# A change to a kernel

A Trainium2 kernel in raw Bass. Each change is traced through the code before it is run; then its result is given, and at the end why.

## The inputs

From the reference program:

~~~python
kernel_name = 'mk_adaln_d1_jaxref_r4_0b277d'
~~~

The reference program's inputs, by name, type and shape:

~~~text
L0_attn_x: float32 [2, 2048, 256]
L0_attn_W_q: float32 [256, 256]
L0_attn_b_q: float32 [256]
L0_attn_W_k: float32 [256, 256]
L0_attn_b_k: float32 [256]
L0_attn_W_v: float32 [256, 256]
L0_attn_b_v: float32 [256]
L0_attn_W_o: float32 [256, 256]
L0_attn_b_o: float32 [256]
L0_attn_W_s: float32 [256, 256]
L0_ffn_router_w: float32 [256, 8]
L0_ffn_router_b: float32 [8]
L0_ffn_w1: float32 [8, 256, 1024]
L0_ffn_b1: float32 [8, 1024]
L0_ffn_w2: float32 [8, 1024, 256]
L0_ffn_b2: float32 [8, 256]
L0_c: float32 [2, 256]
L0_wmod: float32 [256, 1536]
~~~

## The kernel

This version passes the check below. Parts that the changes do not touch are left out, as marked.

~~~python
from contextlib import ExitStack
import concourse.bass as bass
from concourse import mybir
F32 = mybir.dt.float32
BF16 = mybir.dt.bfloat16
F32R = mybir.dt.float32r
I32 = mybir.dt.int32
U32 = mybir.dt.uint32
ALU = mybir.AluOpType
ACT = mybir.ActivationFunctionType
AX = mybir.AxisListType
P = 128
NB = 2
# ... lines 14 to 21 left out
CH = 512
CT = CH // P
NCH = T // CH
EPS = 1e-5
SCALE = float(HD) ** -0.5
E = 8
FF = 1024
NF = FF // P
CAP = 512
CC = CAP // P
SPLIT = 3
SCORE_BANKS = 3
PIECES = 2
PAIRS_Q = (0, 0, 1)
PAIRS_K = (0, 1, 0)
KROWS = HD * len(PAIRS_Q)
MROWS = KROWS + PIECES
HALF = 64
NBUF = 3
PAD = 192
HALVES = 2
TH = T // HALVES
UNITS = G * HALVES
STEPS = UNITS * KT
STRIP = TH // 4
QT = TH // P
LEAD = 8
AHEAD = KT + LEAD
EARLY = 3
EARLY_GROUPS = 25
BLOCK = 3
DELAY = 2
UNIT_CHUNKS = 2 * KT
BLOCKS = -(-UNIT_CHUNKS // BLOCK)
FIRST_BLOCK = UNIT_CHUNKS - (BLOCKS - 1) * BLOCK
# ... lines 57 to 66 stand in the diff
        self.base, self.round, self.per, self.n = 0, 0, 0, 0
    def loop(self, reg, per):
        self.base += self.n
        self.round, self.per, self.n = reg, per, 0
    def end(self, rounds):
        assert self.n == self.per, (self.n, self.per)
        self.base += rounds * self.per
        self.round, self.per, self.n = 0, 0, 0
    def __call__(self, ins):
        ins.then_inc(self.sem, 1)
        self.n += 1
        self.engine.wait_ge(self.sem, self.base + self.round * self.per + self.n)
def adaln_moe_block(nc, x, w_q, b_q, w_k, b_k, w_v, b_v, w_o, b_o, w_s, router_w, router_b,
                    w1, b1, w2, b2, c, w_mod, out):
    ctx = ExitStack()
    with ctx:
        ctx.enter_context(nc.allow_non_contiguous_dma("small columns of biases"))
        def sb(name, shape, dt=F32):
            return ctx.enter_context(nc.sbuf_tensor(name, shape, dt))
        def sem(name):
            return ctx.enter_context(nc.semaphore(name))
        q_parts = nc.dram_tensor("q_parts", (PIECES, D, NB * T + PAD), F32, kind="Internal").ap()
        k_parts = nc.dram_tensor("k_parts", (PIECES, D, NB * T + PAD), F32, kind="Internal").ap()
        m_dram = nc.dram_tensor("m_rows", (UNITS, PIECES, 2, CH), F32, kind="Internal").ap()
        r_dram = nc.dram_tensor("inverse_sums", (G // HG * HALVES, HG, TH), F32, kind="Internal").ap()
        o_dram = nc.dram_tensor("o_rows", (UNITS, P, STRIP), F32, kind="Internal").ap()
        h2_dram = nc.dram_tensor("h2_rows", (NB * T, D), F32, kind="Internal").ap()
        ps = ctx.enter_context(nc.psum_tensor("ps", [P, 8 * 512], F32))
        def bank(i, n=1):
            return ps[:, i * 512:(i + n) * 512]
        ident = sb("ident", [P, P])
        ident_bf = sb("ident_bf", [P, P], BF16)
        iota_i = sb("iota_i", [P, P], I32)
        mod_row = sb("mod_row", [P, NB, 4, D])
        mod_col = sb("mod_col", [P, 4, KD, NB])
# ... lines 102 to 117 left out
        pt = sb("pt", [P, PTS, TH])
# ... lines 119 to 131 left out
        h_t = [pt[:, 2 * i, :].rearrange("p (k t) -> p k t", k=KD) for i in range(2)]
# ... lines 133 to 136 left out
        def newton(v, link, y, var, root, tmp):
            link(v.reciprocal(y, root))
            link(v.tensor_tensor(tmp, y, y, ALU.mult))
            link(v.tensor_tensor(tmp, tmp, var, ALU.mult))
            link(v.tensor_scalar(tmp, tmp, -0.5, 1.5, ALU.mult, ALU.add))
            link(v.tensor_tensor(y, y, tmp, ALU.mult))
        passed = sem("passed")
        links = {}
        chunks = NB * NCH
        pairs = chunks // 2
# ... lines 147 to 172 left out
        def split_maxima(pool, g, u):
# ... lines 174 to 176 left out
            high, low = (m_parts[:, u % 2, i, :] for i in range(PIECES))
            g.tensor_copy(high.bitcast(F32R), rowmax_t[:]).then_inc(high_made, 1)
            pool.wait_ge(high_made, u + 1)
            g.tensor_tensor(low, rowmax_t[:], high, ALU.subtract).then_inc(parts_made, 1)
# ... lines 181 to 227 left out
        parts = [pt[:, i, :].rearrange("p (s t) -> p s t", s=PIECES) for i in (4, 5, 1, 3)]
# ... lines 229 to 244 left out
        for n in range(NCH + 1, chunks):
            GROUPS_OF[n] = ("u0", "u1", "u2", "u3", "t", "v0", "v1")
        scores_full, scores_out = sem("scores_full"), sem("scores_out")
        def group_at(n, place):
            if place not in GROUPS_OF.get(n, ()):
                return None
            return sum(len(GROUPS_OF[m]) for m in range(NCH, n)) + GROUPS_OF[n].index(place)
# ... lines 252 to 261 left out
        def project_sp(sp):
# ... lines 263 to 299 left out
            for n in range(chunks):
                if n == chunks - 1:
# ... lines 302 to 314 left out
        def project_pool(pool):
            nc.gpsimd.iota(iota_i[:], pattern=[[1, P]], base=P, channel_multiplier=-1).then_inc(iota_done, 1)
# ... lines 317 to 324 left out
            for n in range(NCH, chunks):
                pool.wait_ge(transposed, n - 1)
                for t in range(CT):
                    at = n * CT + t
                    last = nc.gpsimd.tensor_scalar(stage_a[:, n % 2, t * D:(t + 1) * D], x_all[:, at, :],
                                                   mv[:, at, 0:1], rstd[:, at:at + 1], ALU.subtract, ALU.mult)
                last.then_inc(xn_ready_b, 1)
            split_maxima(pool, nc.gpsimd, 0)
        def project_act(act):
# ... lines 334 to 341 left out
            nc.scalar.activation(c_t[:, 1], c_t[:, 0], ACT.Exp, scale=-1.0).then_inc(exp_c, 1)
# ... lines 343 to 351 left out
            def modulate(n):
# ... lines 353 to 355 left out
                for k in range(KD):
                    nc.scalar.activation(h_t[n % 2][:, k, :], bank(k), ACT.Identity,
                                         bias=mod_col[:, 0, k, n // NCH:n // NCH + 1],
                                         scale=mod_col[:, 1, k, n // NCH:n // NCH + 1]).then_inc(ht_ready, 1)
# ... lines 360 to 366 left out
            for n in range(chunks):
                for u in range(4):
# ... lines 369 to 371 left out
                    nc.scalar.activation(parts[u][:, 0].bitcast(F32R), unit_bank(n, u), ACT.Identity,
                                         bias=unit_bias(u)).then_inc(high_done, 1)
                if n < NB:
                    act.wait_ge(gates_full, n + 1)
                    nc.scalar.copy(mod_row[:, n].rearrange("p m d -> p (m d)"), bank(6, 2)).then_inc(gates_out, 1)
                if n + 1 < chunks:
# ... lines 378 to 382 left out
                if n == NCH:
                    act.wait_ge(rstd_ready, 1)
                    nc.scalar.activation(nwt[:, 1, 0:1], nwt[:, 1, 0:1], ACT.Exp, scale=0.0)
        def project_dve(dve):
# ... lines 387 to 392 left out
            def spread(j):
# ... lines 394 to 396 left out
                v.tensor_tensor(mean, half_mean[:, :, 0], half_mean[:, :, 1], ALU.add)
                v.tensor_tensor(tmp, half_mean[:, :, 0], half_mean[:, :, 1], ALU.subtract)
                link(v.tensor_tensor(var, half_sum[:, :, 0], half_sum[:, :, 1], ALU.add))
                v.tensor_scalar(mean, mean, 0.5, None, ALU.mult)
                v.tensor_tensor(tmp, tmp, tmp, ALU.mult)
                link(v.tensor_scalar(var, var, 1.0 / D, EPS, ALU.mult, ALU.add))
                v.scalar_tensor_tensor(var, tmp, 0.25, var, ALU.mult, ALU.add).then_inc(var_done, 1)
# ... lines 404 to 407 left out
            def normalise(n):
                if n > 1:
                    dve.wait_ge(transposed, n - 1)
                for t in range(CT):
                    at = n * CT + t
                    last = v.tensor_scalar(stage_a[:, n % 2, t * D:(t + 1) * D], x_all[:, at, :],
                                           mv[:, at, 0:1], rstd[:, at:at + 1], ALU.subtract, ALU.mult)
                last.then_inc(xn_ready, 1)
            def add_bias_v(n, half):
                dve.wait_ge(v_full, n * 2 + half + 1)
                at = n * CT + half * 2
                v.tensor_tensor(v_all[:, at:at + 2, :], v_bank(n, half).rearrange("p (t d) -> p t d", d=D),
                                bv_row[:].unsqueeze(1).broadcast_to([P, 2, D]), ALU.add).then_inc(v_out, 1)
            def reduce_at(n, place):
                m = group_at(n, place)
                if m is not None:
                    reduce_group(dve, v, m, first_slot)
            dve.wait_ge(iota_done, 1)
            v.tensor_scalar(ident[:], iota_i[:], float(P), None, ALU.is_equal).then_inc(ident_done, 1)
            v.tensor_scalar(ident_bf[:], iota_i[:], float(P), None, ALU.is_equal)
# ... lines 428 to 430 left out
            link(v.tensor_tensor(c_t[:, 1], c_t[:, 0], c_t[:, 2], ALU.mult))
            for k in range(KD):
                for b in range(NB):
                    last = v.tensor_copy(silu_b[:, k, b, :], c_t[:, 1, k, b:b + 1].to_broadcast([P, P]))
# ... lines 435 to 455 left out
            for n in range(chunks):
                for u in range(4):
                    reduce_at(n, f"u{u}")
                    dve.wait_ge(high_done, n * 4 + (u + 1))
                    v.scalar_tensor_tensor(parts[u][:, 1], unit_bank(n, u), unit_bias(u), parts[u][:, 0],
                                           ALU.add, ALU.subtract).then_inc(low_done, 1)
# ... lines 462 to 475 left out
                if n == 2:
# ... lines 477 to 479 left out
                    dve.sem_inc(rstd_ready, 1)
# ... lines 481 to 486 left out
        def scores(pe, s, half):
# ... lines 488 to 494 left out
            if n == 2:
                pe.wait_ge(low_done, chunks * 4 - 1)
# ... lines 497 to 501 left out
        def project_pe(pe):
            mm = nc.tensor.matmul
# ... lines 504 to 515 left out
            def unit(n, u):
# ... lines 517 to 520 left out
                for k in range(KD):
                    last = mm(unit_bank(n, u), w[:, k, (u % 2) * P:(u % 2 + 1) * P], h_t[n % 2][:, k, :],
                              start=k == 0, stop=k == KD - 1)
                last.then_inc(unit_full, 1)
            def values(n, half):
# ... lines 526 to 532 left out
                for t in range(2):
                    for k in range(KD):
                        tok = (half * 2 + t) * P
                        last = mm(v_bank(n, half)[:, t * D:(t + 1) * D], h_t[n % 2][:, k, tok:tok + P],
                                  wv_sb[:, k, :], start=k == 0, stop=k == KD - 1)
                last.then_inc(v_full, 1)
            def gates(b):
# ... lines 540 to 542 left out
                for half in range(2):
                    for k in range(KD):
                        last = mm(bank(6 + half), silu_b[:, k, b, :],
# ... lines 546 to 548 left out
            def columns(m, which, dst):
                for mt in range(KD):
                    for k in range(KD):
                        at = which * D + mt * P
                        last = mm(dst[:, (m * KD + mt) * NB:(m * KD + mt + 1) * NB], wmod_sb[:, k, at:at + P],
                                  c_t[:, 1, k, :], start=k == 0, stop=k == KD - 1)
                return last
            def group_after(n, place):
                m = group_at(n, place)
                if m is None:
# ... lines 559 to 574 left out
            for mt in range(KD):
                for m in range(KD):
                    mm(bank(2)[:, mt:mt + 1], ws_sb[:, m, mt * P:(mt + 1) * P], bq_col[:, m:m + 1],
# ... lines 578 to 583 left out
            for i in range(KD):
                for m in range(KD):
                    last = mm(bank(5)[:, i * D:(i + 1) * D], wqt[:, m, i * P:(i + 1) * P], ws_sb[:, m, :],
# ... lines 587 to 591 left out
            for n in range(chunks):
# ... lines 593 to 605 left out
                if n + 1 < chunks:
                    turn_chunk(n + 1)
                group_after(n, "t")
                for half in range(2):
                    if n == chunks - 1:
# ... lines 611 to 617 left out
        h2_c = pt[:, 0:4:2, :].rearrange("p s (t d) -> p s t d", d=D)
# ... lines 619 to 626 left out
        def take_w1_high(act, e):
            act.wait_ge(weights_in[e % 2], e // 2 * 32 + 32)
            nc.scalar.copy(w1_h[e % 2], w1_sb[e % 2]).then_inc(w1_high, 1)
# ... lines 630 to 645 left out
        def post_sp(sp, load_last_inverse):
            for n in range(chunks):
# ... lines 648 to 652 left out
            sp.wait_ge(out_stored, 16 * chunks)
        def post_act(act, take_last_output):
            def take_h2(n):
                act.wait_ge(h2_turned, n + 1)
                for k in range(KD):
                    nc.scalar.activation(h2_of(n)[:, k, :], turned_bank(k), ACT.Identity,
                                         bias=mod_col[:, 2, k, b_of(n)], scale=mod_col[:, 3, k, b_of(n)]).then_inc(h2t_ready, 1)
# ... lines 660 to 666 left out
            for n in range(chunks):
                if n + 1 < chunks:
                    root(n + 1)
                take_h2(n)
        def post_dve(dve, link, invert_first, invert_last):
            v = nc.vector
            def residual(n):
                par = n % 2
                for half in range(2):
                    dve.wait_ge(y_full, n * 2 + half + 1)
                    rows = xb[:, n * CT + half * 2:n * CT + half * 2 + 2, :]
                    v.tensor_tensor(rows, y_bank(half).rearrange("p (t d) -> p t d", d=D), rows, ALU.add).then_inc(y_out, 1)
# ... lines 679 to 687 left out
            def normalise_rows(n):
# ... lines 689 to 694 left out
                for t in range(CT):
                    last = v.tensor_scalar(xn2[:, par, t, :], xb[:, n * CT + t, :], mv[:, par * CT + t, 0:1],
                                           rstd2[:, par, t:t + 1], ALU.subtract, ALU.mult)
                last.then_inc(xn2_ready, 1)
            def take_logits(n):
                dve.wait_ge(l_full, n + 1)
                v.tensor_tensor(logits[:, n * CT:(n + 1) * CT, :],
                                logits_bank(n)[:, 0:CT * E].rearrange("p (t e) -> p t e", e=E),
                                rb_row[:].unsqueeze(1).broadcast_to([P, CT, E]), ALU.add).then_inc(l_out, 1)
# ... lines 704 to 707 left out
            for n in range(chunks):
                if n + 1 == 3:
                    invert_last()
                if n + 1 < chunks:
# ... lines 712 to 715 left out
            take_logits(chunks - 1)
# ... lines 717 to 732 left out
        def post_pe(pe):
# ... lines 734 to 753 left out
            for n in range(chunks):
                turn_h2(n)
                if n + 2 < chunks:
                    project_rows(pe, n + 2)
                route(n)
        with nc.Block() as block:
# ... lines 760 to 769 left out
            def chunks_of(block):
                u, b = divmod(block, BLOCKS)
                end = u * UNIT_CHUNKS + FIRST_BLOCK + b * BLOCK
                return range(end - (BLOCK if b else FIRST_BLOCK), end)
# ... lines 774 to 785 left out
            def normalise(g, k, f):
                part = ao[:, k, f * TH:(f + 1) * TH]
                return g.tensor_tensor(part, part, inv[:, f * TH:(f + 1) * TH], ALU.mult)
            @block.sync
            def _(sp):
                project_sp(sp)
                def load_next(g):
                    sp.wait_ge(scores_full, (g + 1) * HALVES * KT * 2)
                    if g == 0:
                        for w in range(4):
                            sp.wait_ge(stored[w], stored_by(w, chunks))
# ... lines 797 to 824 left out
                for u in range(UNITS):
# ... lines 826 to 831 left out
                    if u == 2:
                        sp.wait_ge(v_out, chunks * 2)
                        sp.wait_ge(low_done, chunks * 4)
# ... lines 835 to 855 left out
            def _(pool):
# ... lines 857 to 874 left out
                link.base = 3
                sign, size = (stage_b[:, j, 0:NB * D].rearrange("p (b d) -> p b d", b=NB) for j in range(2))
                for m in (0, 3):
                    gates = mod_row[:, :, m, :]
                    link(g.tensor_scalar(sign, gates, 0.0, 2.0, ALU.is_ge, ALU.mult))
                    link(g.tensor_scalar(sign, sign, -1.0, None, ALU.add))
                    link(g.tensor_tensor(size, gates, sign, ALU.mult))
                    link(g.tensor_scalar(size, size, 0.25, None, ALU.max))
                    link(g.tensor_tensor(gates, size, sign, ALU.mult))
                link(g.tensor_scalar(mod_row[:, :, 2, :], mod_row[:, :, 2, :], 1.0, None, ALU.add))
                for b in range(NB):
                    ga = mod_row[:, b, 0, :]
                    link(g.tensor_tensor(wog[:, b], wo_sb, ga.unsqueeze(1).broadcast_to([P, KD, D]), ALU.mult))
                    link(g.tensor_tensor(gbo[:, b, :], bo_row, ga, ALU.mult))
                link.base, link.n = link.base + link.n, 0
                for u in range(1, UNITS):
                    split_maxima(pool, g, u)
                    if 6 <= u < 6 + 2 * NB:
# ... lines 893 to 895 left out
                        g.tensor_tensor(xb[:, t:t + half, :], xb[:, t:t + half, :],
                                        gbo[:, b:b + 1, :].broadcast_to([P, half, D]), ALU.add).then_inc(xb_ready, 1)
# ... lines 898 to 905 left out
            def _(act):
                project_act(act)
                def take_output(u):
# ... lines 909 to 911 left out
                    nc.scalar.copy(o_sb[:, u % 2, :], acc).then_inc(acc_out, 1)
                for n in range(STEPS * 2):
# ... lines 914 to 916 left out
                    if half == 0 and s in (0, 2):
                        act.wait_ge(v_full, chunks * 2 - 2 + s)
                    if half == 0 and s in (1, 3, 4, 5):
                        w = (2, 3, 0, 1)[(1, 3, 4, 5).index(s)]
                        act.wait_ge(stored[w], stored_by(w, chunks))
# ... lines 922 to 924 left out
                    nc.scalar.activation(pt[:, s % PTS, half * CH:(half + 1) * CH], bank(n % SCORE_BANKS),
                                         ACT.Exp, scale=SCALE).then_inc(scores_out, 1)
# ... lines 927 to 946 left out
            def _(pe):
                project_pe(pe)
                mm = nc.tensor.matmul
                def next_group(n):
# ... lines 951 to 955 left out
                    if n == EARLY_GROUPS:
                        pe.wait_ge(low_done, chunks * 4)
                        pe.wait_ge(v_out, chunks * 2 - 1)
                    pe.wait_ge(groups_out, n - 1)
                    fill_group(pe, n, group_slot(n))
                def weigh(block):
                    u, b = divmod(block, BLOCKS)
                    h = u // HALVES
                    if b == 0:
                        pe.wait_ge(v_staged, h + 1)
                        pe.wait_ge(v_out, chunks * 2)
# ... lines 967 to 970 left out
                    for s in sorted({n // 2 for n in ready}):
                        kt = s % KT
                        halves = [n % 2 for n in ready if n // 2 == s]
                        first, many = halves[0], len(halves)
                        probs = pt[:, s % PTS, first * CH:(first + many) * CH].rearrange("p (h t) -> p h t", h=many)
                        for j in range(4):
                            last = mm(acc[32 * j:32 * (j + 1), first * QB:(first + many) * QB], v_st[:, h % NBUF, kt, :],
                                      probs[:, :, j * QB:(j + 1) * QB], start=kt == 0, stop=kt == KT - 1)
                    last.then_inc(pv_done, 1)
                next_group(EARLY_GROUPS)
                for s in range(1, EARLY):
                    for half in range(2):
                        scores(pe, s, half)
                blocks = UNITS * BLOCKS
                group, chunk = EARLY_GROUPS + 1, 2 * EARLY
                for block in range(DELAY, blocks):
                    weigh(block - DELAY)
                    b = block % BLOCKS
                    many = FIRST_BLOCK if b == DELAY else BLOCK
                    twice = b != DELAY and (b == 0 or b > DELAY and b % 2 == 1) or block == 2 * DELAY
                    for n in range(many):
                        if n == (0 if twice or b == DELAY else 1) and group < STEPS:
                            next_group(group)
                            group += 1
                        scores(pe, *divmod(chunk, 2))
                        chunk += 1
                    if twice and group < STEPS:
                        next_group(group)
                        group += 1
                    if block == blocks - DELAY:
                        project_rows(pe, 0)
                for block in range(blocks - DELAY, blocks):
                    weigh(block)
                post_pe(pe)
        with_x.close()
        with ExitStack() as s2:
# ... lines 1007 to 1020 stand in the diff
            below = sb2("below", [P, P], BF16)
            col_row = sb2("col_row", [P, P], BF16)
            masks2 = sb2("masks2", [P, 2, 2 * P], BF16)
            masks = sb2("masks", [P, 2, E, NT], BF16)
            restart = sb2("restart", [P, E, NT], BF16)
            run = sb2("run", [P, E, NT], BF16)
            ahead = sb2("ahead", [P, E, NT], BF16)
            n_gt = sb2("n_gt", [P, E], BF16)
            n_gt_f = sb2("n_gt_f", [P, E])
            need = sb2("need", [P, E])
            sel = sb2("sel", [P, E, NT], BF16)
            place_i = stage_b[:, 1, 0:E * NT].bitcast(I32).rearrange("p (e t) -> p e t", e=E)
            lane = sb2("lane", [P, E, NT], I32)
            quarter = sb2("quarter", [P, E, NT], I32)
            score_e = stage_b[:, 1, E * NT:2 * E * NT].rearrange("p (e t) -> p e t", e=E)
            value = sb2("value", [P, E, NT, 5], BF16)
            in_quarter = sb2("in_quarter", [P, NT, CC], BF16)
            placed = sb2("placed", [P, NT, 32], BF16)
            one_hot = stage_b[:, 0, :].bitcast(BF16).rearrange("p (s t d) -> p s t d", s=2, t=8)
            codes = sb2("codes", [P, CC])
            row_of = sb2("row_of", [P, CC])
            weights = sb2("weights", [P, 2, CC])
            weights_2 = sb2("weights_2", [P, 2, CC])
            list_t = sb2("list_t", [P, P])
            token_f = sb2("token_f", [P, CC])
            token = sb2("token", [P, E, CC], U32)
            gate = sb2("gate", [P, E, CC])
            second = sb2("second", [P, 2, E, CC])
            w1_l = sb2("w1_l", [P, 2, KD, FF], F32R)
            def take_w1_low(pool, e):
                pool.wait_ge(w1_high, e - PLAIN + 1)
# ... lines 1052 to 1057 stand in the diff
            with nc.Block() as block:
                @block.sync
                def _(sp):
                    for n in range(chunks):
                        sp.wait_ge(h2_ready, n * 2 + 2)
                        sp.dma_start(h2_rows[:, n * CT:(n + 1) * CT, :], h2_c[:, n % 2]).then_inc(h2_stored[n % 2], 16)
                    for par in range(2):
                        sp.wait_ge(h2_stored[par], 16 * pairs)
                @block.gpsimd
                def _(pool):
                    g = nc.gpsimd
                    g.memset(ones_bf[:], 1.0)
                    g.iota(col_row[:], pattern=[[1, P]], base=0, channel_multiplier=0, allow_small_or_imprecise_dtypes=True)
                    g.iota(value[:, :, :, 0], pattern=[[0, E], [0, NT]], base=0, channel_multiplier=1,
                           allow_small_or_imprecise_dtypes=True)
                    g.iota(value[:, :, :, 1], pattern=[[0, E], [1, NT]], base=0, channel_multiplier=0,
                           allow_small_or_imprecise_dtypes=True)
                    g.memset(restart[:], 1.0).then_inc(link_pool_sem, 1)
                    links["pool"].n += 1
                    pool.wait_ge(link_pool_sem, links["pool"].base + links["pool"].n)
                    g.memset(restart[:, :, 0:1], 0.0).then_inc(consts, 1)
                    g.iota(codes[:], pattern=[[P, CC]], base=TAKEN, channel_multiplier=0, allow_small_or_imprecise_dtypes=True)
                    g.memset(placed[:], 0.0)
                    link = links["pool"]
                    for strip in range(4):
                        link(g.iota(row_of[32 * strip:32 * (strip + 1), :], pattern=[[-5, CC]], base=0, channel_multiplier=1,
                                    allow_small_or_imprecise_dtypes=True))
                    g.tensor_scalar(weights[:, 0, :], row_of[:], 0.0, None, ALU.is_equal)
                    g.tensor_scalar(weights_2[:, 0, :], row_of[:], 1.0, float(P), ALU.is_equal, ALU.mult)
                    g.tensor_scalar(weights[:, 1, :], row_of[:], 2.0, None, ALU.is_ge)
                    link(g.tensor_scalar(weights_2[:, 1, :], row_of[:], 4.0, None, ALU.is_le))
                    g.tensor_tensor(weights[:, 0, :], weights[:, 0, :], weights_2[:, 0, :], ALU.add)
                    g.tensor_tensor(weights[:, 1, :], weights[:, 1, :], weights_2[:, 1, :], ALU.mult)
                    pool.wait_ge(score_done, 1)
                    link(g.tensor_copy(score_e[:], logits[:].rearrange("p t e -> p e t")))
                    for i in range(SPLIT):
                        link(g.tensor_copy(value[:, :, :, 2 + i], score_e[:]))
                        if i < SPLIT - 1:
                            link(g.tensor_tensor(score_e[:], score_e[:], value[:, :, :, 2 + i], ALU.subtract))
                @block.scalar
# ... lines 1098 to 1115 stand in the diff
                                    ALU.subtract).then_inc(exps_in, 1)
                    dve.wait_ge(exps_done, 1)
                    link(v.reduce_sum(peak[:], logits[:], AX.X))
# ... lines 1119 to 1152 stand in the diff
                        src = bank(2).bitcast(BF16)[:, m * 2 * P:(m + 1) * 2 * P].rearrange("p (t e) -> p e t", e=E)
                        last = v.tensor_copy(masks[:, m], src)
                    link(last)
                    gt, eq = masks[:, 0], masks[:, 1]
                    flat = lambda a: a.rearrange("p e t -> p (e t)")
                    def count_ahead(mask):
                        link(v.tensor_tensor_scan(flat(run[:]), flat(restart[:]), flat(mask), 0.0, ALU.mult, ALU.add))
                        v.tensor_tensor(ahead[:], run[:], mask, ALU.subtract).then_inc(prefix_in, 1)
                    link(v.reduce_sum(n_gt_f[:], gt, AX.X))
                    link(v.tensor_copy(n_gt[:], n_gt_f[:]))
                    dve.wait_ge(consts, 1)
                    count_ahead(eq)
                    dve.wait_ge(prefix_out, 1)
                    link(v.tensor_scalar(need[:], bank(3)[:, 0:E], -1.0, float(CAP), ALU.mult, ALU.add))
                    order = lambda b: b[:, 0:E * NT].rearrange("p (e t) -> p e t", e=E)
                    link(v.tensor_tensor(sel[:], order(bank(4)), need[:].unsqueeze(2).broadcast_to([P, E, NT]), ALU.is_lt))
                    link(v.tensor_tensor(sel[:], sel[:], eq, ALU.mult))
                    link(v.tensor_tensor(sel[:], sel[:], gt, ALU.add))
                    count_ahead(sel[:])
                    dve.wait_ge(prefix_out, 2)
                    place = bank(5)[:, 0:E * NT]
                    link(v.scalar_tensor_tensor(flat(place_i[:]), flat(sel[:]), float(TAKEN), place, ALU.mult, ALU.add))
                    v.tensor_scalar(lane[:], place_i[:], P - 1, None, ALU.bitwise_and)
                    link(v.tensor_scalar(quarter[:], place_i[:], 2 * TAKEN - P, None, ALU.bitwise_and))
                @block.tensor
                def _(pe):
                    mm = nc.tensor.matmul
                    def turn_rows(g):
                        n, half = divmod(g, 2)
                        if g > 1:
                            pe.wait_ge(h2_ready, g - 1)
                        for t in range(2):
                            for k in range(KD):
                                at = (half * 2 + t) * P
                                last = nc.tensor.transpose(bank(6 + half)[:, t * D + k * P:t * D + (k + 1) * P],
                                                           h2_of(n)[:, k, at:at + P], ident[:])
                        last.then_inc(rows_turned, 1)
                    turn_rows(0)
                    turn_rows(1)
                    pe.wait_ge(score_done, 1)
                    for i in range(2):
# ... lines 1194 to 1204 stand in the diff
                            at = (m * 2 + i) * P
                            last = nc.tensor.transpose(bank(2).bitcast(BF16)[:, at:at + P], masks2[:, m, i * P:(i + 1) * P], ident_bf[:])
                    last.then_inc(masks_turned, 1)
                    flat = lambda a: a.rearrange("p e t -> p (e t)")
                    for j, mask in enumerate((masks[:, 1], sel[:])):
                        pe.wait_ge(prefix_in, j + 1)
                        if j == 0:
                            pe.wait_ge(consts, 1)
                            mm(bank(3)[:, 0:E], ones_bf[:], n_gt[:], start=True, stop=True)
                        mm(bank(4 + j)[:, 0:E * NT], ones_bf[:], flat(ahead[:]), start=True, stop=False)
                        mm(bank(4 + j)[:, 0:E * NT], below[:], flat(mask), start=False, stop=True).then_inc(prefix_out, 1)
            gather_at = sb2("gather_at", [P, 2, CC], U32)
            scatter_at = sb2("scatter_at", [P, 2, CC], U32)
            gb_tok = pt[:, 4, :].rearrange("p (c d) -> p c d", c=CC)
            contrib = pt[:, 5, :].rearrange("p (c d) -> p c d", c=CC)
            tok_rows = ao_c
            tok_h = qp[:, 0:2, :].rearrange("p s (k t) -> p s k t", k=KD)
            tok_l = kp[:, 2, :].rearrange("p (s k t) -> p s k t", s=2, k=KD)
            tok_f = [pt[:, e, :].rearrange("p (k t) -> p k t", k=KD) for e in range(PLAIN)]
            hid = ao[:].rearrange("p a b -> p (a b)")[:, 0:NF * CAP].rearrange("p (f t) -> p f t", f=NF)
            rows_in = [sem(f"rows_in{p}") for p in range(2)]
            gather_set, scatter_set, added = sem("gather_set"), sem("scatter_set"), sem("added")
            tok_turned, tok_out, hid_full, hid_out = sem("tok_turned"), sem("tok_out"), sem("hid_full"), sem("hid_out")
            sums_added, tok_high = sem("sums_added"), sem("tok_high")
            eo_full, eo_out, contrib_ready = sem("eo_full"), sem("eo_out"), sem("contrib_ready")
            out_flat = out.rearrange("b t d -> (b t) d")
            eo_banks = (4, 5, 7, 4)
            def experts(body):
                for e in range(E):
                    body(e, e // 2, e % 2, e + 2 < E)
            with nc.Block() as block:
                @block.sync
                def _(sp):
                    def body(e, i, par, more):
                        if more:
# ... lines 1240 to 1244 left out
                def _(pool):
                    def gather(e, par):
                        pool.wait_ge(gather_set, e + 1)
                        pool.sem_inc(passed, 1)
# ... lines 1249 to 1252 left out
                    pool.sem_inc(sums_added, 1)
                    gather(0, 0)
                    gather(1, 1)
                    def body(e, i, par, more):
# ... lines 1257 to 1260 left out
                        for cc in range(CC):
                            pool.wait_ge(contrib_ready, e * CC + (cc + 1))
                            pool.sem_inc(passed, 1)
                            nc.gpsimd.indirect_dma_start(
                                out_flat, bass.IndirectOffsetOnAxis(ap=scatter_at[:, par, cc:cc + 1], axis=0),
                                contrib[:, cc, :], None, compute_op=ALU.add).then_inc(added, 16)
                        pool.wait_ge(added, e * (16 * CC) + 16 * CC)
                        pool.sem_inc(sums_added, 1)
# ... lines 1269 to 1272 left out
                def _(act):
                    act.sem_inc(hid_out, 2)
                    def take_tokens_high(e, par):
                        act.wait_ge(tok_turned, e + 1)
                        for k in range(KD):
                            nc.scalar.copy(tok_h[:, par, k, :], bank(k)).then_inc(tok_high, 1)
                    def take_list(n):
                        act.wait_ge(listed, n * 4 + 6)
                        nc.scalar.copy(list_t[:], bank(6)[:, 0:P]).then_inc(list_out, 1)
                    take_list(0)
                    take_list(1)
                    def body(e, i, par, more):
                        for f in range(NF):
                            act.wait_ge(hid_full, e * NF + (f + 1))
                            nc.scalar.activation(hid[:, f, :], bank(2 + f % 2), ACT.Relu,
                                                 bias=b1_col[:, bass.ds(e * NF + f, 1)]).then_inc(hid_out, 1)
# ... lines 1289 to 1296 left out
                def _(dve):
                    link, v = links["dve"], nc.vector
                    dve.sem_inc(eo_out, CC)
                    dve.sem_inc(tok_out, 2)
                    def take_tokens(e, par):
# ... lines 1302 to 1306 left out
                        for k in range(KD):
                            dve.wait_ge(tok_high, (e - PLAIN) * KD + k + 1)
                            v.tensor_tensor(tok_l[:, par, k, :], bank(k), tok_h[:, par, k, :].bitcast(F32),
                                            ALU.subtract).then_inc(tok_out, 1)
                    def make_one_hot(n):
                        dve.wait_ge(listed, n * 4 + 2)
                        link(v.tensor_tensor(in_quarter[:], quarter[:, bass.ds(n, 1), :].squeeze(1).unsqueeze(2).broadcast_to([P, NT, CC]),
                                             codes[:].unsqueeze(1).broadcast_to([P, NT, CC]), ALU.is_equal))
                        link(v.tensor_tensor(placed[:, :, 0:CC * 5].rearrange("p t (c v) -> p t c v", c=CC), value[:, bass.ds(n, 1), :, :].squeeze(1).unsqueeze(2).broadcast_to([P, NT, CC, 5]),
                                             in_quarter[:].unsqueeze(3).broadcast_to([P, NT, CC, 5]), ALU.mult))
                        for g8 in range(4):
                            dve.wait_ge(listed, n * 4 + (g8 + 1))
                            v.tensor_tensor(one_hot[:, g8 % 2], lane[:, bass.ds(n, 1), g8 * 8:(g8 + 1) * 8].squeeze(1).unsqueeze(2).broadcast_to([P, 8, P]),
                                            col_row[:].unsqueeze(1).broadcast_to([P, 8, P]), ALU.is_equal).then_inc(hot, 1)
                    def take_list(n, par):
# ... lines 1322 to 1324 left out
                        v.tensor_scalar(second[:, 0, bass.ds(n, 1), :].squeeze(1), made[:, 0], float(T), None, ALU.is_lt)
                        v.tensor_scalar(second[:, 1, bass.ds(n, 1), :].squeeze(1), made[:, 0], float(T), None, ALU.is_ge)
                        v.tensor_copy(token[:, bass.ds(n, 1), :].squeeze(1), made[:, 0])
                        v.tensor_copy(gather_at[:, par, :], made[:, 0]).then_inc(gather_set, 1)
                    def body(e, i, par, more):
# ... lines 1330 to 1333 left out
                        for cc in range(CC):
                            last = v.tensor_scalar(gb_tok[:, cc, :], mod_row[:, 0, 3, :],
                                                   second[:, 0, bass.ds(e, 1), cc], None, ALU.mult)
                        link(last)
                        for cc in range(CC):
                            last = v.scalar_tensor_tensor(gb_tok[:, cc, :], mod_row[:, 1, 3, :],
                                                          second[:, 1, bass.ds(e, 1), cc], gb_tok[:, cc, :], ALU.mult, ALU.add)
# ... lines 1341 to 1346 left out
                        for cc in range(CC):
                            dve.wait_ge(eo_full, e * CC + (cc + 1))
                            ins = v.tensor_tensor(contrib[:, cc, :], bank(eo_banks[cc])[:, 0:D],
                                                  b2_row[:, bass.ds(e, 1), :].squeeze(1), ALU.add)
                            ins.then_inc(eo_out, 1)
                            dve.wait_ge(eo_out, e * CC + (cc + 1 + CC))
                            v.scalar_tensor_tensor(contrib[:, cc, :], contrib[:, cc, :], gate[:, bass.ds(e, 1), cc],
                                                   gb_tok[:, cc, :], ALU.mult, ALU.mult).then_inc(contrib_ready, 1)
# ... lines 1355 to 1361 left out
                def _(pe):
                    mm = nc.tensor.matmul
# ... lines 1364 to 1371 left out
                    def sum_list(n, g8):
# ... lines 1373 to 1375 left out
                        for t in range(8):
                            tile = g8 * 8 + t
                            strip = 32 * (t % 4)
                            last = mm(bank(6)[strip:strip + 32, 0:P], placed[:, tile, :], one_hot[:, g8 % 2, t, :],
                                      start=tile < 4, stop=tile >= NT - 4)
                        last.then_inc(listed, 1)
                    def make_list(n):
                        pe.wait_ge(list_out, n + 1)
                        mm(bank(6)[:, 2 * P:2 * P + 2 * CC], list_t[:], weights[:].rearrange("r v c -> r (v c)"),
                           start=True, stop=True).then_inc(list_made, 1)
                    pe.sem_inc(listed, 2)
# ... lines 1387 to 1390 left out
                    def body(e, i, par, more):
# ... lines 1392 to 1398 left out
                        for f in range(NF):
                            pe.wait_ge(hid_out, e * NF + (f + 1))
                            for i, (w, t, k) in enumerate(products):
                                last = mm(bank(2 + f % 2), w[:, k, f * P:(f + 1) * P], t[:, k, :],
# ... lines 1403 to 1411 left out
                        for cc in range(CC):
                            pe.wait_ge(eo_out, e * CC + (CC, 2, 3, CC + 1)[cc])
                            for f in range(NF):
                                last = mm(bank(eo_banks[cc])[:, 0:D], hid[:, f, cc * P:(cc + 1) * P], w2_sb[par][:, f, :],
# ... lines 1416 to 1435 left out
~~~

## The check

Each version is built for the chip and then run in the instruction-level simulator with its race detector on. The run must end, and the outputs must be finite and agree with the reference within bounds. A version can fail by a data race, a semaphore race, a deadlock, NaN or inf, wrong values, a read of memory that it has not written, or a refusal by the build. The simulator fills memory that was never written with NaN and refuses most reads of bytes that still belong to an earlier tile.

## Change 1, to the kernel above

~~~diff
--- before.py
+++ after.py
@@ -57,10 +57,11 @@
 QB = CH // 4
 PTS = 6
 HG = D // HD // KD
-BITS = 7
+DIGITS = (8, 7)
+LOW_BITS = 2 * DIGITS[1]
 PLAIN = 2
 TAKEN = 2 * CAP
-TOPBIT = 29
+ROUNDS = sum(DIGITS)
 class Link:
     def __init__(self, engine, sem):
         self.engine, self.sem = engine, sem
@@ -1007,14 +1008,21 @@
             def sb2(name, shape, dt=F32):
                 return s2.enter_context(nc.sbuf_tensor(name, shape, dt))
             peak = sb2("peak", [P, NT])
-            by_row = sb2("by_row", [P, 2, P])
-            above = sb2("above", [P, 2 * P], BF16)
-            count = sb2("count", [P, 1], BF16)
-            cand = sb2("cand", [P, 1], I32)
-            flip = sb2("flip", [P, 1], I32)
-            with_next = sb2("with_next", [P, 1], I32)
-            half_bit = sb2("half_bit", [P, 1], I32)
-            bit = sb2("bit", [P, 1])
+            high, low, bits_high, bits_low = (pt[:, 4, i * 2 * P:(i + 1) * 2 * P] for i in range(4))
+            bits_high, bits_low = bits_high.bitcast(I32), bits_low.bitcast(I32)
+            above = sb2("above", [P, 2, 2 * P], BF16)
+            signs = sb2("signs", [P, 2 * P], BF16)
+            count = sb2("count", [P, 2], BF16)
+            sign_sum = sb2("sign_sum", [P, 1], BF16)
+            minus_256 = sb2("minus_256", [P, 1], BF16)
+            limits = sb2("limits", [P, 3])
+            next_base = sb2("next_base", [P, 3])
+            steps_of = sb2("steps_of", [P, 3])
+            passes = sb2("passes", [P, 3])
+            passed_n = sb2("passed_n", [P, 1])
+            base = sb2("base", [P, 1])
+            found = sb2("found", [P, 1])
+            same_m2 = sb2("same_m2", [P, P], BF16)
             same = sb2("same", [P, P], BF16)
             same_i = sb2("same_i", [P, P], I32)
             ones_bf = sb2("ones_bf", [P, P], BF16)
@@ -1052,6 +1060,8 @@
                 nc.gpsimd.tensor_tensor(w1_l[:, e % 2], w1_sb[e % 2], w1_h[e % 2].bitcast(F32),
                                         ALU.subtract).then_inc(w1_low, 1)
             exps_in, exps_done, score_done, turned_s = sem("exps_in"), sem("exps_done"), sem("score_done"), sem("turned_s")
+            limits_set, data_set, signed, low_cut, low_made = (
+                sem(n) for n in ("limits_set", "data_set", "signed", "low_cut", "low_made"))
             counted, totalled, masks_done, masks_turned = sem("counted"), sem("totalled"), sem("masks_done"), sem("masks_turned")
             prefix_in, prefix_out, consts = sem("prefix_in"), sem("prefix_out"), sem("consts")
             hot, listed, list_out, list_made = sem("hot"), sem("listed"), sem("list_out"), sem("list_made")
@@ -1098,18 +1108,32 @@
                 def _(act):
                     act.wait_ge(exps_in, 1)
                     nc.scalar.activation(logits[:], logits[:], ACT.Exp).then_inc(exps_done, 1)
-                    for g in range(2 * chunks):
+                    def take_rows(g):
                         n, half = divmod(g, 2)
                         act.wait_ge(rows_turned, g + 1)
                         if n > 1 and half == 0:
                             act.wait_ge(h2_stored[n % 2], n // 2 * 16)
                         nc.scalar.copy(h2_c[:, n % 2, half * 2:half * 2 + 2, :],
                                        bank(6 + half).rearrange("p (t d) -> p t d", d=D)).then_inc(h2_ready, 1)
+                    for r in range(ROUNDS):
+                        phase = r // DIGITS[0]
+                        act.wait_ge(data_set, phase + 1)
+                        act.wait_ge(limits_set, r + 1)
+                        with nc.allow_low_precision(reason="a sum of 256 signs is exact"):
+                            nc.scalar.activation(signs[:], (high, low)[phase], ACT.Sign, bias=limits[:, 2:3], scale=-1.0,
+                                                 accum_out=sign_sum[:]).then_inc(signed, 1)
+                        if r == 0:
+                            act.wait_ge(low_cut, 1)
+                            nc.scalar.copy(low, bits_low).then_inc(low_made, 1)
+                        take_rows(r)
+                    take_rows(ROUNDS)
                 @block.vector
                 def _(dve):
                     link, v = links["dve"], nc.vector
                     link(v.tensor_scalar(same_i[:], iota_i[:], E - 1, None, ALU.bitwise_and))
                     v.tensor_scalar(same[:], same_i[:], 0.0, None, ALU.is_equal)
+                    v.tensor_scalar(same_m2[:], same_i[:], 0.0, -2.0, ALU.is_equal, ALU.mult)
+                    v.memset(minus_256[:], -256.0)
                     v.tensor_scalar(below[:], iota_i[:], float(P), None, ALU.is_gt)
                     link(v.reduce_max(peak[:], logits[:], AX.X))
                     v.tensor_tensor(logits[:], logits[:], peak[:].unsqueeze(2).broadcast_to([P, NT, E]),
@@ -1119,34 +1143,54 @@
                     link(v.reciprocal(peak[:], peak[:]))
                     v.tensor_tensor(logits[:], logits[:], peak[:].unsqueeze(2).broadcast_to([P, NT, E]),
                                     ALU.mult).then_inc(score_done, 1)
-                    v.memset(cand[:], 1 << TOPBIT)
-                    link(v.memset(bit[:], float(1 << TOPBIT)))
+                    def start_digits(phase):
+                        step, half_step = 4.0 ** (DIGITS[phase] - 1), 0.5
+                        if phase == 0:
+                            step, half_step = step * (1 << LOW_BITS), half_step * (1 << LOW_BITS)
+                        for j in range(3):
+                            v.memset(steps_of[:, j:j + 1], (j + 1) * step)
+                            last = v.memset(limits[:, j:j + 1], (j + 1) * step - half_step)
+                        v.memset(base[:], -half_step)
+                        link(last)
+                        dve.sem_inc(limits_set, 1)
+                    start_digits(0)
                     dve.wait_ge(turned_s, 1)
-                    link(v.tensor_copy(by_row[:], bank(0)[:, 0:2 * P].rearrange("p (a b) -> p a b", a=2)))
-                    def probe(rounds, last=False):
-                        v.tensor_scalar(above[:], by_row[:].rearrange("p a b -> p (a b)"), cand[:].bitcast(F32), None,
-                                        ALU.is_ge, ALU.add, accum_out=count[:]).then_inc(counted, 1)
-                        base = cand
-                        if not last:
-                            link(v.tensor_scalar(half_bit[:], bit[:], 0.5, None, ALU.mult))
-                            v.tensor_tensor(with_next[:], cand[:], half_bit[:], ALU.bitwise_xor)
-                            base = with_next
-                        dve.wait_ge(totalled, rounds + 1)
-                        link(v.tensor_scalar(flip[:], bank(1)[:, 0:1], float(CAP), bit[:], ALU.is_lt, ALU.mult))
-                        if not last:
-                            v.tensor_scalar(bit[:], bit[:], 0.5, None, ALU.mult)
-                        link(v.tensor_tensor(cand[:], base[:], flip[:], ALU.bitwise_xor))
-                    with dve.Fori(0, TOPBIT // BITS) as i:
-                        link.loop(i, 3 * BITS)
-                        for j in range(BITS):
-                            probe(i * BITS + j)
-                    link.end(TOPBIT // BITS)
-                    for j in range(TOPBIT // BITS * BITS, TOPBIT):
-                        probe(j)
-                    probe(TOPBIT, last=True)
+                    bits = bank(0)[:, 0:2 * P].bitcast(I32)
+                    link(v.tensor_scalar(bits_high, bits, (1 << 30) - (1 << LOW_BITS), None, ALU.bitwise_and))
+                    link(v.tensor_copy(high, bits_high))
+                    dve.sem_inc(data_set, 1)
+                    def digit(r):
+                        phase = r // DIGITS[0]
+                        k = r - phase * DIGITS[0]
+                        step = 4.0 ** (DIGITS[phase] - 1 - k) * (1 if phase else 1 << LOW_BITS)
+                        last_digit = k == DIGITS[phase] - 1
+                        for j in range(2):
+                            v.tensor_scalar(above[:, j, :], (high, low)[phase], limits[:, j:j + 1], None, ALU.is_ge, ALU.add,
+                                            accum_out=count[:, j:j + 1]).then_inc(counted, 1)
+                        if r == 0:
+                            v.tensor_scalar(bits_low, bits, (1 << LOW_BITS) - 1, None, ALU.bitwise_and).then_inc(low_cut, 1)
+                        if not last_digit:
+                            v.scalar_tensor_tensor(next_base[:], steps_of[:], 0.25, base[:].to_broadcast([P, 3]), ALU.mult, ALU.add)
+                            v.tensor_scalar(steps_of[:], steps_of[:], 0.25, None, ALU.mult)
+                        dve.wait_ge(totalled, r + 1)
+                        link(v.tensor_scalar(passes[:], bank(1)[:, 0:3], -2.0 * CAP, None, ALU.is_le, ALU.add, accum_out=passed_n[:]))
+                        if not last_digit:
+                            link(v.scalar_tensor_tensor(limits[:], passed_n[:].to_broadcast([P, 3]), step, next_base[:],
+                                                        ALU.mult, ALU.add))
+                            dve.sem_inc(limits_set, 1)
+                        link(v.scalar_tensor_tensor(base[:], passed_n[:], step, base[:], ALU.mult, ALU.add))
+                    for r in range(DIGITS[0]):
+                        digit(r)
+                    link(v.tensor_scalar(found[:], base[:], 0.5 * (1 << LOW_BITS), None, ALU.add))
+                    dve.wait_ge(low_made, 1)
+                    link(v.scalar_tensor_tensor(low, high, found[:], low, ALU.subtract, ALU.add))
+                    dve.sem_inc(data_set, 1)
+                    start_digits(1)
+                    for r in range(DIGITS[0], ROUNDS):
+                        digit(r)
+                    link(v.tensor_scalar(found[:], base[:], 0.5, None, ALU.add))
                     for m, op in enumerate((ALU.is_gt, ALU.is_equal)):
-                        last = v.tensor_scalar(masks2[:, m, :], by_row[:].rearrange("p a b -> p (a b)"),
-                                               cand[:].bitcast(F32), None, op)
+                        last = v.tensor_scalar(masks2[:, m, :], low, found[:], None, op)
                     last.then_inc(masks_done, 1)
                     dve.wait_ge(masks_turned, 1)
                     for m in range(2):
@@ -1194,11 +1238,15 @@
                         last = nc.tensor.transpose(bank(0)[:, i * P:(i + 1) * P],
                                                    logits[:].rearrange("p t e -> p (t e)")[:, i * P:(i + 1) * P], ident[:])
                     last.then_inc(turned_s, 1)
-                    for j in range(TOPBIT + 1):
-                        pe.wait_ge(counted, j + 1)
-                        mm(bank(1)[:, 0:1], same[:], count[:], start=True, stop=True).then_inc(totalled, 1)
-                        if j % 2 and j // 2 + 2 < 2 * chunks:
-                            turn_rows(j // 2 + 2)
+                    for r in range(ROUNDS):
+                        pe.wait_ge(limits_set, r + 1)
+                        mm(bank(1)[:, 2:3], same[:], minus_256[:], start=True, stop=False)
+                        pe.wait_ge(signed, r + 1)
+                        mm(bank(1)[:, 2:3], same[:], sign_sum[:], start=False, stop=True)
+                        pe.wait_ge(counted, r * 2 + 2)
+                        mm(bank(1)[:, 0:2], same_m2[:], count[:], start=True, stop=True).then_inc(totalled, 1)
+                        if r + 2 < 2 * chunks:
+                            turn_rows(r + 2)
                     pe.wait_ge(masks_done, 1)
                     for m in range(2):
                         for i in range(2):
~~~

### Trace

1. Hunks in order.
 - Constants: `BITS`, `TOPBIT` go; `DIGITS = (8, 7)`, `LOW_BITS = 14`, `ROUNDS = 15` come.
 - Buffers: `by_row`, `cand`, `flip`, `bit` and others go. `high, low, bits_high, bits_low` are views of `pt[:, 4, :]`; new small tiles are `above`, `signs`, `count`, `limits`, `steps_of`, `base` and more.
 - Semaphores: five new ones, `limits_set, data_set, signed, low_cut, low_made`.
 - ScalarE: a Sign pass with an accumulator each round, one copy into `low`, and `take_rows` spread between rounds.
 - VectorE: `same_m2`, `minus_256`, `start_digits`, `digit`, and masks made from `low`.
 - TensorE: three matmuls a round into columns 0 to 2 of bank 1, and `turn_rows(r + 2)`.

2. Shapes. `E * NT` fills two 128-column transposes, so NT = 32 with E = 8. NT tiles over NB = 2 give T = 2048, TH = 1024, NCH = 4, chunks = 8. Four views of 2 * P = 256 elements fill slot 4's 1024 exactly. `h2_c` takes slots 0 and 2, and `gb_tok` takes slot 4 only in the later block. The placement of `h2_of` is left out, so a clash there cannot be settled. The new small tiles roughly replace the old ones, so growth is small.

3. Arithmetic, phase 0. Softmax values are at most 1.0, bits 0x3F800000, below 2^30. The mask `(1 << 30) - (1 << LOW_BITS)` keeps 16 bits, so `high` is exact in fp32. Eight base-4 digits cover those 16 bits. `base` starts at -2^13 and limits are (j+1)*step - 2^13, never equal to a multiple of 2^14, so Sign never yields 0. Sign of limit - x sums to 256 - 2*count; with `minus_256` through `same` it becomes -2*count. Columns 0 and 1 use `same_m2`, also -2*count. The test `-2.0 * CAP` with `is_le` means count >= CAP. Sums of 256 signs and counts up to 256 are exact in BF16.

4. Arithmetic, phase 1. `found` = base + 2^13 recovers the exact high part. `low` becomes (high - found) + low: within [0, 2^14) where the high part matches, at least 2^14 above it, negative below it. Rounding of large differences does not change this. Seven digits cover 2^14, and the final `found` is base + 0.5, an integer. `is_gt` and `is_equal` then split correctly. Values close.

5. Bank 1 groups. Per round: column 2 with `start=True`, column 2 accumulating, then columns 0:2 with `start=True`. The Trainium skill's PSUM page says that a first matmul clears the written bits of the whole bank, and not the data. The column-2 sum is finished before the third matmul clears bits, so it stands. Overwriting bank 1 in round r waits for `limits_set >= r + 1`. That increment follows `link(... passes[:] ...)`, which waits for the read of round r-1. At r = 8 it follows `start_digits(1)`, later still. No bank conflict.

6. Semaphore counts. `limits_set`: 1 from `start_digits(0)`, 7 from digits 0..6, 1 from `start_digits(1)`, 6 from digits 8..13, total 15 = the last wait. `data_set` reaches 2, `counted` 30, `signed` 15. Every `dve.sem_inc` stands after a link wait.

7. Can the three engines block each other? At r = 0 VectorE posts counted 2 and `low_cut` before waiting on `totalled`; ScalarE signs, copies `low`, takes row 0 (`rows_turned` 1 was posted before the loop). TensorE's `turn_rows(2)` needs h2_ready 1, which follows. At r = 13 `turn_rows(15)` needs 14, from `take_rows(13)`. At r = 14 the guard 16 < 16 fails, and `take_rows(14)`, then `take_rows(15)`, find their rows turned. It runs to the end.

8. Cross-engine reuse. `sign_sum` is rewritten in r+1 only after `limits_set >= r + 2`, past `totalled`. The last matmul completes after the one reading `sign_sum`, as matmuls complete in order. `limits` is rewritten after `totalled`, which lies behind `signed`. `low` is rewritten by VectorE after `low_made`. `bits_low` is read by ScalarE after `low_cut`. `minus_256` and `same_m2` precede the link that guards `limits_set` 1. All of these close.

9. Operands. The bias `limits[:, 2:3]` is a [P, 1] pointer. The BF16 accumulator output of Sign stands under `allow_low_precision`; the BF16 `count` accumulator has the former form. Each VectorE instruction here takes at most one PSUM tensor. Legal as far as printed.

10. Same-engine dependences on VectorE. The Trainium skill's VectorE page says that the drain does not make a read after a write safe and that a semaphore is the ordering. In `digit`, `passes`, `limits` and `base` writes are linked. In `start_digits` the lines are `last = v.memset(limits[:, j:j + 1], ...)`, then `v.memset(base[:], -half_step)`, then `link(last)`. Which instruction does the link count? `last` is the `limits` memset, issued before the `base` memset. The wait is therefore met without `base` having been written.

11. Does a later wait cover `base`? Phase 0: after `start_digits(0)` come `link(v.tensor_scalar(bits_high, ...))` and `link(v.tensor_copy(high, ...))`. Those later VectorE completions cover the memset, so digit 0 is safe.

12. Phase 1: after `start_digits(1)` comes `digit(8)`. It issues two `above` instructions with `counted` increments and no VectorE wait. `r == 0` is false, and k = 0 is not the last digit. Next is `v.scalar_tensor_tensor(next_base[:], steps_of[:], 0.25, base[:].to_broadcast([P, 3]), ...)`, reading `base`. The `dve.wait_ge(totalled, r + 1)` stands after it. Between the `base` memset and this read no semaphore orders the two. `steps_of` is safe, since its memsets precede the counted `last`.

13. Would it also misread? The same page reports that one intervening VectorE op removed the measured staleness, and two stand here, so the value is probably right. A detector that asks for a semaphore between dependent accesses on one engine would still report it, on every schedule. The in-place `steps_of` update after its read is only a write after a read on an in-order queue, a lesser doubt.

14. Weighing. Values, counts, bank use and progress hold. The one unclosed access is the read of `base` by `next_base` at r = 8, after a link placed on the wrong memset. The forecast is a data race on `base`, with a remaining chance that two intervening instructions satisfy the detector.

Verdict before the run: it fails with a data race (chance of passing: 35 in 100).

### Result

The version failed with a data race.

~~~text
RaceCondition: Single-core race (core 0)
READ(base) without proper synchronization with prior op WRITE(base) which is DVE instruction #1571, but this READ is only synchronized with DVE instructions through #1570.
Prior Instruction I-26463 : DVE Memset out=[dt.float32@base_set:[[1, 128], [1, 1]]] mode=Const constant=3204448256 
Current Instruction I-26468 : DVE TensorScalarPtr out=[dt.float32@next_base_set:[[3, 128], [1, 3]]] in=[dt.float32@steps_of_set:[[3, 128], [1, 3]], 0.25, dt.float32@base_set:[[1, 128], [0, 3]]] op0=AluOpType.mult reverse0=False op1=AluOpType.add reverse1=False apply_transpose=False is_tensor_scalar_addr=False is_scalar_tensor_tensor=True is_tensor_tensor_scan=False negate_second_output=False 
~~~

## Trying a fix

Steps 10 and 12 found it. `link(last)` counts the third `limits` memset, #1570. The `base` memset is #1571, and digit 8 reads `base` in the `next_base` instruction, I-26468, before any further wait. The link must count the `base` memset.

~~~diff
--- before.py
+++ after.py
@@ -1150,7 +1150,6 @@
                         for j in range(3):
                             v.memset(steps_of[:, j:j + 1], (j + 1) * step)
-                            last = v.memset(limits[:, j:j + 1], (j + 1) * step - half_step)
-                        v.memset(base[:], -half_step)
-                        link(last)
+                            v.memset(limits[:, j:j + 1], (j + 1) * step - half_step)
+                        link(v.memset(base[:], -half_step))
                         dve.sem_inc(limits_set, 1)
                     start_digits(0)
~~~

The link now counts the last memset of `start_digits`, so its wait covers `base`, `limits` and `steps_of` before `limits_set` is raised. The number of link increments is unchanged, and no buffer or wait is added. Phase 0 already ran through the same digit code. The remaining risk is a fault that only phase 1 reaches, in the second digits, the masks or the later blocks; recounting finds none. Chance of passing: 88 in 100.

The patched version passed the check.

The run confirms that linking the `base` memset closes the race and that no second fault stood behind it for the check; the patched version was not run on a chip. The patch cures the fault. It keeps the count of link increments and all of the change, and it delays `limits_set` only until one more memset has completed. No other printed place needs the same mend.

## Why change 1 failed

A wait on a semaphore covers an engine's work only through the instruction that carries the increment, and the detector holds a read after a write on one engine to that rule. The VectorE page agrees that the DRAIN makes no such read safe. Before the change, `link(v.memset(bit[:], float(1 << TOPBIT)))` stood on the last of the starting memsets, so it covered `cand` too. With two instructions between the write and the read, whether a chip would read a stale `base` is unclear, and not run.

The trace in hindsight. The forecast was right, and steps 10 to 12 decided it.

Step 2 leaves the placement of `h2_of` open, and its space remark rests on a rough estimate. Step 13 rightly doubted harm on a chip; the result settles only that the detector objects despite the two intervening instructions. Since the patched version passed with only this hunk changed, the check raises nothing against the in-place `steps_of` update doubted there.

To carry over. When a change groups several VectorE writes under one semaphore link, check that the linked instruction is the last one issued, and follow each later write to its first reader for every call, since another call may be covered by links that follow it.
